# A change to a kernel

A Trainium2 kernel in raw Bass. Each change is traced through the code before it is run; then its result is given, and at the end why.

## The inputs

From the reference program:

~~~python
kernel_name = 'mk_early_fusion_embed_d1_tok_img512_r4_c27e4c'
~~~

The reference program's inputs, by name, type and shape:

~~~text
x: float32 [64, 3, 224, 224]
x_txt: int32 [64, 77]
L0_tok_W: float32 [128, 2352]
L0_tok_b: float32 [128]
L0_tok_class_token: float32 [1, 128]
L0_tok_pos_embed: float32 [65, 128]
L0_txt_p: float32 [1]
L0_attn_Wl: float32 [16, 128, 128]
L0_attn_bl: float32 [16, 128]
L0_attn_Wq: float32 [16, 128, 32]
L0_attn_Wk: float32 [16, 128, 32]
L0_attn_Wv: float32 [16, 128, 32]
L0_attn_Wo: float32 [128, 512]
L0_attn_bo: float32 [128]
L0_ffn_gate_w: float32 [16, 128]
L0_ffn_re_w1: float32 [16, 128, 512]
L0_ffn_re_b1: float32 [16, 512]
L0_ffn_re_w2: float32 [16, 512, 128]
L0_ffn_re_b2: float32 [16, 128]
L0_ffn_se_w1: float32 [2, 128, 512]
L0_ffn_se_b1: float32 [2, 512]
L0_ffn_se_w2: float32 [2, 512, 128]
L0_ffn_se_b2: float32 [2, 128]
~~~

## The kernel

This version passes the check below. Parts that the changes do not touch are left out, as marked.

~~~python
import concourse.bass as bass
from concourse import mybir
from contextlib import ExitStack
F32 = mybir.dt.float32
BF16 = mybir.dt.bfloat16
I32 = mybir.dt.int32
U32 = mybir.dt.uint32
ALU = mybir.AluOpType
ACT = mybir.ActivationFunctionType
AX = mybir.AxisListType
IMAGES, CHANNELS, SIDE = 64, 3, 224
GRID, PATCH = 8, 28
# ... lines 13 to 22 left out
MAIN = 128
TAIL = SEQ - MAIN
# ... lines 25 to 43 left out
def build(nc, x, x_txt, tok_W, tok_b, tok_cls, tok_pos, txt_p, Wl, bl, Wq, Wk, Wv, Wo, bo,
          gate_w, re_w1, re_b1, re_w2, re_b2, se_w1, se_b1, se_w2, se_b2, out):
    ctx = ExitStack()
    with ctx:
# ... lines 48 to 51 left out
        bank = [ctx.enter_context(nc.psum_tensor(f"bank{i}", [128, 512], F32)) for i in range(8)]
# ... lines 53 to 624 left out
        BLOCK = 32
        SETS, OWN = 4, 4
        xs = carve(2 * (MAIN + BLOCK)).rearrange("p (u s) -> p u s", u=2)
# ... lines 628 to 632 left out
        probs_a = [carve(OWN * MAIN) for _ in range(SETS)]
        catT = carve(SETS * SEQ).rearrange("p (r s) -> p r s", r=SETS)
        nmax_t, rsum_t, rinv_t = (carve(SETS) for _ in range(3))
        probs_t = carve(SETS * (MAIN + BLOCK)).rearrange("p (r s) -> p r s", r=SETS)
        probsT_t = carve(SETS * (MAIN + BLOCK)).rearrange("p (r s) -> p r s", r=SETS)
        q_tail = carve(HEADS * BLOCK).rearrange("p (g h s) -> p g h s", g=QUADS, h=QH)
        assert wk[0] <= 9600, wk[0]
        QZ_AT = W_ELEMS - HEADS * SEQ - HEADS * MAIN
        probs_b = [region[:, QZ_AT + r * OWN * MAIN:QZ_AT + (r + 1) * OWN * MAIN] for r in range(SETS)]
        probs = (probs_a, probs_b)
        probsT = region[:, W_ELEMS - HEADS * SEQ:].rearrange("p (r j s) -> p r j s", r=SETS, j=OWN)
        mask_main = sb("mask_main", [128, OWN, MAIN], BF16)
# ... lines 645 to 652 left out
        st_mm, maxt_done, expt_done, normt_done, tt_mm, tt_ev, tb_ev = (sem(n) for n in (
            "st_mm", "maxt_done", "expt_done", "normt_done", "tt_mm", "tt_ev", "tb_ev"))
        cat_ev, o_mm, resid = sem("cat_ev"), sem("o_mm"), sem("resid")
        rinv_done, rinvt_done = sem("rinv_done"), sem("rinvt_done")
        def at(i, u, per, c):
            return i * (2 * per) + (u * per + c)
        def head_of(r, j):
            return SETS * j + r
        def attn_masks_pool(pool):
# ... lines 662 to 664 left out
            nc.gpsimd.affine_select(out=mask_main[:, :, :], in_=mask_main[:, :, :], compare_op=ALU.is_ge, fill=MASKED,
                                    base=0, pattern=[[0, OWN], [-1, MAIN]], channel_multiplier=1).then_inc(mask_ready, 1)
            pool.wait_ge(mask_ready, 3)
            for j in range(OWN):
                for k in range(2):
                    pool.dma_start(mask_tail[j * BLOCK:j * BLOCK + TAIL, k, MAIN:SEQ],
# ... lines 671 to 678 left out
        def v_fill(pe, u):
            nc.tensor.matmul(bank[7][:, :], xs[:, u, 0:MAIN], qkv_w[:, 2, :, :], start=True, stop=True).then_inc(v_mm, 1)
        def v_tail_fill(pe, u):
            for j in range(OWN):
                last = nc.tensor.matmul(bank[6][j * BLOCK:(j + 1) * BLOCK, 0:SETS * HD], xs[:, u, MAIN:MAIN + BLOCK],
                                        qkv_w[:, 2, SETS * j:SETS * j + SETS, :], start=True, stop=True)
            last.then_inc(v_mm, 1)
        def st_fill(pe, u):
            for p in range(2):
                rows = slice(2 * HD * p, 2 * HD * p + 2 * HD)
                for k in range(2):
                    for g in range(QUADS):
                        last = nc.tensor.matmul(bank[6 + p][BLOCK * g:BLOCK * g + BLOCK, k * SEQ:(k + 1) * SEQ],
# ... lines 692 to 694 left out
        def s_fill(pe, u):
            for g in range(QUADS):
                for r in range(SETS):
                    rows = slice(HD * r, HD * r + HD)
                    last = nc.tensor.matmul(bank[r][:, g * MAIN:(g + 1) * MAIN], qk[u][rows, g, 0:MAIN],
                                            qk[u][rows, QUADS + g, 0:MAIN], start=(g == 0),
                                            stop=(g == QUADS - 1))
                    if g == QUADS - 1:
                        last.then_inc(s_mm[r], 1)
        def tt_fill(pe):
            for r in range(SETS):
                last = nc.tensor.transpose(bank[5][:, r * 128:(r + 1) * 128], probs_t[:, r, 0:MAIN], ident[:, :])
            last.then_inc(tt_mm, 1)
        def o_fill(pe):
            for r in range(SETS):
                last = nc.tensor.matmul(bank[4][:, 0:SEQ], woT[:, r, :], catT[:, r, :], start=(r == 0), stop=(r == SETS - 1))
            last.then_inc(o_mm, 1)
        def attn_pe(pe):
            pe.wait_ge(mask_dma, MASK_DMA)
            pe.wait_ge(fold_ev, FOLD_EV)
            pe.wait_ge(xs_ready, 1)
            qk_fill(pe, 0, 0)
            qk_fill(pe, 0, 1)
            pe.wait_ge(qk_ev, 1)
            qk_fill(pe, 0, 2)
            pe.wait_ge(qk_ev, 3)
            s_fill(pe, 0)
            pe.wait_ge(xs_ready, 2)
            qk_fill(pe, 1, 0)
            qk_fill(pe, 1, 1)
            pe.wait_ge(qk_ev, 4)
            qk_fill(pe, 1, 2)
            pe.wait_ge(qk_ev, 5)
            v_fill(pe, 0)
            pe.wait_ge(qk_ev, 6)
            pe.wait_ge(pad_ready, PADS)
            v_tail_fill(pe, 0)
            pe.wait_ge(v_ev, 2)
            pe.wait_ge(qt_ready, 1)
            st_fill(pe, 0)
            def image(i, u, first):
                w = 1 - u
                def t_fill(r):
                    for j in range(OWN):
                        last = nc.tensor.transpose(bank[r][:, j * MAIN:(j + 1) * MAIN],
                                                   probs[u][r][:, j * MAIN:(j + 1) * MAIN], ident[:, :])
                    last.then_inc(t_mm, 1)
                def f_tail_fill():
                    for r in range(SETS):
                        nc.tensor.matmul(bank[4 + r // 2][:, (r % 2) * SEQ:(r % 2 + 1) * SEQ], v_own[:, r, :, :],
                                         probsT_t[:, r, 0:SEQ], start=(r % 2 == 0), stop=False)
                def f_fill(r):
                    if r < 3:
                        pe.wait_ge(t_ev, at(i, u, 3, r + 1))
                    else:
                        pe.wait_ge(ta_ev, at(i, u, 1, 1))
                    settle(pe)
                    for j in range(OWN):
                        n = head_of(r, j)
                        last = nc.tensor.matmul(bank[4 + r // 2][j * HD:(j + 1) * HD, (r % 2) * SEQ:(r % 2 + 1) * SEQ],
                                                v_main[u][:, n * HD:(n + 1) * HD], probsT[:, r, j, :],
                                                start=False, stop=(r % 2 == 1))
                    last.then_inc(f_mm, 1)
                pe.wait_ge(qk_ev, at(i, u, 3, 3 + 3))
                settle(pe)
                s_fill(pe, w)
                pe.wait_ge(expt_done, at(i, u, 4, 2))
                pe.wait_ge(xs_ready, at(i, u, 1, 3))
                qk_fill(pe, u, 0)
                pe.wait_ge(expt_done, at(i, u, 4, 4))
                qk_fill(pe, u, 1)
                if not first:
                    pe.wait_ge(cat_ev, at(i, u, 2, 0))
                    o_fill(pe)
                pe.wait_ge(norm_done, at(i, u, HEADS, HEADS))
                settle(pe)
                pe.wait_ge(max_done, at(i, u, HEADS, HEADS + 2 * OWN))
                t_fill(0)
                t_fill(1)
                pe.wait_ge(normt_done, at(i, u, 4, 4))
                tt_fill(pe)
                pe.wait_ge(qk_ev, at(i, u, 3, 6 + 1))
                qk_fill(pe, u, 2)
                pe.wait_ge(max_done, at(i, u, HEADS, HEADS + HEADS))
                t_fill(2)
                pe.wait_ge(qk_ev, at(i, u, 3, 6 + 2))
                v_fill(pe, w)
                pe.wait_ge(tb_ev, at(i, u, 1, 1))
                f_tail_fill()
                pe.wait_ge(qk_ev, at(i, u, 3, 6 + 3))
                settle(pe)
                v_tail_fill(pe, w)
                pe.wait_ge(v_ev, at(i, u, 2, 1))
                f_fill(0)
                t_fill(3)
                f_fill(1)
                pe.wait_ge(v_ev, at(i, u, 2, 2 + 2))
                pe.wait_ge(qt_ready, at(i, u, 1, 2))
                settle(pe)
                st_fill(pe, w)
                f_fill(2)
                f_fill(3)
            image(0, 0, True)
            image(0, 1, False)
            with pe.Fori(1, IMAGES // 2) as i:
                for u in range(2):
                    image(i, u, False)
            pe.wait_ge(cat_ev, 2 * IMAGES)
            o_fill(pe)
        PADS = 5
        def attn_pool(pool):
            def stage(u, at_col):
                nc.gpsimd.tensor_copy(xs[:, u, 0:SEQ], xT[:, at_col]).then_inc(xs_ready, 1)
            def spread(u):
                nc.gpsimd.tensor_tensor(q_tail[:, :, :, 0:TAIL],
                                        qk[u][:, 0:QUADS, MAIN:SEQ].unsqueeze(2).to_broadcast([128, QUADS, QH, TAIL]),
                                        head_rows[:, :].unsqueeze(1).unsqueeze(3).to_broadcast([128, QUADS, QH, TAIL]), ALU.mult).then_inc(qt_ready, 1)
            def own_values():
                nc.gpsimd.tensor_tensor(v_own, v_tail.rearrange("p (r d) -> p r d", r=SETS).unsqueeze(2).to_broadcast([128, SETS, OWN, HD]),
                                        head_rows[:, :].unsqueeze(1).unsqueeze(3).to_broadcast([128, SETS, OWN, HD]),
                                        ALU.mult).then_inc(vo_ready, 1)
            def norm_tail():
                for r in range(SETS):
                    nc.gpsimd.tensor_scalar(probs_t[:, r, 0:SEQ], probs_t[:, r, 0:SEQ], rinv_t[:, r:r + 1], 0.0,
                                            ALU.mult, ALU.add).then_inc(normt_done, 1)
            def norm(v, r):
                for j in range(OWN):
                    n = OWN * r + j
                    p = probs[v][r][:, j * MAIN:(j + 1) * MAIN]
                    nc.gpsimd.tensor_scalar(p, p, rinv[:, n:n + 1], 0.0, ALU.mult, ALU.add).then_inc(norm_done, 1)
            nc.gpsimd.memset(xT[:, TOKENS:], 0.0).then_inc(pad_ready, 1)
            pool.wait_ge(norm1.done, norm1.over)
            stage(0, slice(0, SEQ))
            stage(1, slice(SEQ, 2 * SEQ))
            nc.gpsimd.memset(xs[:, :, SEQ:], 0.0).then_inc(pad_ready, 1)
            nc.gpsimd.memset(q_tail[:, :, :, TAIL:], 0.0).then_inc(pad_ready, 1)
            nc.gpsimd.memset(probsT_t[:, :, 0:MAIN], 0.0).then_inc(pad_ready, 1)
            nc.gpsimd.memset(probs_t[:, :, SEQ:], 0.0).then_inc(pad_ready, 1)
            pool.wait_ge(dve_const, SETUP_ROWS)
            pool.wait_ge(pad_ready, PADS)
            def image(i, u, head):
                w = 1 - u
                if not head:
                    pool.wait_ge(rinvt_done, at(i, u, 1, 1))
                    settle(pool)
                    norm_tail()
                    pool.wait_ge(st_mm, at(i, u, 2, 2))
                    settle(pool)
                pool.wait_ge(qk_ev, at(i, u, 3, 3 + 2))
                settle(pool)
                spread(w)
                for r in range(SETS - 1):
                    pool.wait_ge(rinv_done, at(i, u, SETS, SETS + r + 1))
                    settle(pool)
                    norm(w, r)
                pool.wait_ge(v_mm, at(i, u, 2, 2 + 2))
                settle(pool)
                stage(w, bass.ds(i * (2 * SEQ) + (u + 3) * SEQ, SEQ))
                pool.wait_ge(v_ev, at(i, u, 2, 2 + 2))
                settle(pool)
                own_values()
                pool.wait_ge(rinv_done, at(i, u, SETS, SETS + SETS))
                settle(pool)
                norm(w, SETS - 1)
            image(-1, 1, True)
            with pool.Fori(0, IMAGES // 2) as i:
                for u in range(2):
                    image(i, u, False)
        def attn_act(act):
            def v_evac(u):
                nc.scalar.copy(v_main[u], bank[7][:, :]).then_inc(v_ev, 1)
            def v_tail_evac():
                nc.scalar.copy(v_tail, bank[6][:, 0:SETS * HD]).then_inc(v_ev, 1)
            def tail_exps(p):
                for k in range(2):
                    r = 2 * p + k
                    nc.scalar.activation(probs_t[:, r, 0:SEQ], probs_t[:, r, 0:SEQ], ACT.Exp, bias=nmax_t[:, r:r + 1],
                                         scale=-1.0, accum_out=rsum_t[:, r:r + 1]).then_inc(expt_done, 1)
            def image(i, u, head):
                w = 1 - u
                def exps(r):
                    for j in range(OWN):
                        n = OWN * r + j
                        p = probs[w][r][:, j * MAIN:(j + 1) * MAIN]
                        act.wait_ge(max_done, at(i, u, HEADS, HEADS + n + 1))
                        nc.scalar.activation(p, p, ACT.Exp, bias=nmax[:, n:n + 1], scale=-1.0,
                                             accum_out=rsum[:, n:n + 1]).then_inc(exp_done, 1)
                exps(0)
                exps(1)
                exps(2)
                act.wait_ge(v_mm, at(i, u, 2, 2 + 1))
                v_evac(w)
                exps(3)
                act.wait_ge(v_mm, at(i, u, 2, 2 + 2))
                v_tail_evac()
                if head:
                    act.wait_ge(pad_ready, PADS)
                else:
                    act.wait_ge(t_mm, at(i, u, SETS, SETS))
                    nc.scalar.copy(probsT[:, SETS - 1, :, 0:MAIN],
                                   bank[SETS - 1][:, :].rearrange("p (j s) -> p j s", j=OWN)).then_inc(ta_ev, 1)
                for p in range(2):
                    act.wait_ge(maxt_done, at(i, u, SETS, SETS + 2 * p + 2))
                    tail_exps(p)
                if not head:
                    act.wait_ge(f_mm, at(i, u, SETS, SETS))
                    for p in range(2):
                        nc.scalar.copy(catT[:, 2 * p:2 * p + 2, :],
                                       bank[4 + p][:, 0:2 * SEQ].rearrange("p (r s) -> p r s", r=2)).then_inc(cat_ev, 1)
            image(-1, 1, True)
            with act.Fori(0, IMAGES // 2) as i:
                for u in range(2):
                    image(i, u, False)
        def attn_dve(dve):
            dve.sem_inc(resid, 1)
            def qk_evac(u, j):
                n = min(3, 8 - 3 * j)
                nc.vector.tensor_tensor(qk[u][:, 3 * j:3 * j + n, :],
                                        bank[6 + j % 2][:, 0:n * SEQ].rearrange("p (k s) -> p k s", k=n),
                                        qkv_b[:, 3 * j:3 * j + n].unsqueeze(2).to_broadcast([128, n, SEQ]),
                                        ALU.add).then_inc(qk_ev, 1)
            def tail_maxes(p):
                settle(dve)
                for k in range(2):
                    r = 2 * p + k
                    nc.vector.tensor_tensor_reduce(probs_t[:, r, 0:SEQ], bank[6 + p][:, k * SEQ:(k + 1) * SEQ], mask_tail[:, k, :],
                                                   -1.0, 3.0e38, ALU.add, ALU.min, accum_out=nmax_t[:, r:r + 1]).then_inc(maxt_done, 1)
            def tail_inverse():
                nc.vector.reciprocal(rinv_t, rsum_t).then_inc(rinvt_done, 1)
            for j in range(3):
                dve.wait_ge(qk_mm, j + 1)
                qk_evac(0, j)
            def image(i, u, head, first):
                w = 1 - u
                def mask_maxes(r):
                    dve.wait_ge(s_mm[r], at(i, u, 1, 2))
                    settle(dve)
                    for j in range(OWN):
                        n = OWN * r + j
                        nc.vector.tensor_tensor_reduce(probs[w][r][:, j * MAIN:(j + 1) * MAIN], bank[r][:, j * MAIN:(j + 1) * MAIN],
                                                       mask_main[:, 0, :], -1.0, 3.0e38, ALU.add, ALU.min,
                                                       accum_out=nmax[:, n:n + 1]).then_inc(max_done, 1)
                def inverse(r):
                    dve.wait_ge(exp_done, at(i, u, HEADS, HEADS + OWN * r + OWN))
                    nc.vector.reciprocal(rinv[:, OWN * r:OWN * r + OWN], rsum[:, OWN * r:OWN * r + OWN]).then_inc(rinv_done, 1)
                def later_qk(j):
                    dve.wait_ge(qk_mm, at(i, u, 3, 6 + j + 1))
                    qk_evac(u, j)
                def t_evac(r):
                    dve.wait_ge(t_mm, at(i, u, SETS, r + 1))
                    nc.vector.tensor_copy(probsT[:, r, :, 0:MAIN], bank[r][:, :].rearrange("p (j s) -> p j s", j=OWN)).then_inc(t_ev, 1)
                mask_maxes(0)
                if not head:
                    dve.wait_ge(expt_done, at(i, u, 4, 4))
                    tail_inverse()
                mask_maxes(1)
                later_qk(0)
                mask_maxes(2)
                later_qk(1)
                mask_maxes(3)
                if not head:
                    if not first:
                        dve.wait_ge(o_mm, at(i, u, 1, 0))
# ... lines 958 to 971 stand in the diff
                    t_evac(2)
                inverse(2)
                if not head:
                    dve.wait_ge(norm_done, at(i, u, HEADS, HEADS))
                inverse(3)
                for p in range(2):
                    dve.wait_ge(st_mm, at(i, u, 2, 2 + p + 1))
                    tail_maxes(p)
            image(-1, 1, True, False)
            image(0, 0, False, True)
            image(0, 1, False, False)
            with dve.Fori(1, IMAGES // 2) as i:
                for u in range(2):
                    image(i, u, False, False)
            dve.wait_ge(o_mm, IMAGES)
            here = hT[:, (IMAGES - 1) * SEQ:IMAGES * SEQ]
            nc.vector.scalar_tensor_tensor(here, bank[4][:, 0:SEQ], out_b[:, :], here, ALU.add, ALU.add).then_inc(resid, 1)
        expert_w = region[:, :].rearrange("p (e w) -> p e w", w=EW)
        LATE = QZ_AT // EW
        early_w, late_w = sem("early_w"), sem("late_w")
        EARLY_W, LATE_W = 32 * LATE, 32 * (ALL_EXPERTS - LATE)
        def w1_blocks(w, k):
            return w[:, k * 128:(k + 1) * 128]
        def w2_blocks(w, k):
            return w[:, HIDDEN + k * 128:HIDDEN + (k + 1) * 128]
        def weights_sp(sp):
            sp.wait_ge(piece_mm, RING + PIECES * TURNS_1)
            sp.wait_ge(fold_mm, QUADS + 3)
            fill_sp(sp)
            for e in range(ALL_EXPERTS):
                if e == LATE:
                    sp.wait_ge(o_mm, IMAGES)
                got = early_w if e < LATE else late_w
                w1, w2 = (se_w1[e, :, :], se_w2[e, :, :]) if e < SHARED else (re_w1[e - SHARED, :, :], re_w2[e - SHARED, :, :])
                sp.dma_start(expert_w[:, e, 0:HIDDEN], w1).then_inc(got, 16)
                sp.dma_start(expert_w[:, e, HIDDEN:2 * HIDDEN].rearrange("p (k h) -> p k h", k=FB),
                             w2.rearrange("(k p) h -> p k h", p=128)).then_inc(got, 16)
        GT = 4
        GROUPS = DISPATCHED // GT
        GTOK = GT * 128
        GE = GT * EXPERTS
        KEEP = DISPATCHED * EXPERTS + DISPATCHED * TOPK + 2 * LISTED + 3 * EXPERTS + 128
        wk[0] = 9600 - KEEP
        combine = carve(DISPATCHED * EXPERTS).rearrange("p (t e) -> p t e", e=EXPERTS)
        row_of = carve(DISPATCHED * TOPK).rearrange("p (t k) -> p t k", k=TOPK)
        expert_of = carve(LISTED).bitcast(I32)
        slot_of = carve(LISTED).bitcast(I32)
        e_iota, first_slot, next_slot = (carve(EXPERTS) for _ in range(3))
        before = carve(64).bitcast(BF16)
        ones_b = carve(64).bitcast(BF16)
        assert wk[0] <= 9600, wk[0]
        wk[0] = 0
        xg = [carve(GTOK) for _ in range(2)]
        act_s = [carve(FB * PASS).rearrange("p (k s) -> p k s", k=FB) for _ in range(SHARED)]
        stats6 = carve(GT * 6).rearrange("p (t c) -> p t c", c=6)
        meanvar = carve(GT * 2).rearrange("p (t c) -> p t c", c=2)
        var_e, half_y = carve(GT), carve(GT)
        rstd = [carve(GT) for _ in range(2)]
        shift = [carve(GT) for _ in range(2)]
        logits = carve(GE).rearrange("p (t e) -> p t e", e=EXPERTS)
        row1, row2 = carve(GT), carve(GT)
        top_v = carve(GT * 8).rearrange("p (t k) -> p t k", k=8)
        top_i = carve(GT * 8).rearrange("p (t k) -> p t k", k=8).bitcast(U32)
        top_f = carve(GT * TOPK).rearrange("p (t k) -> p t k", k=TOPK)
        top_e = carve(GT * TOPK).rearrange("p (t k) -> p t k", k=TOPK)
        hit = carve(TOPK * GE).rearrange("p (t k e) -> p t k e", k=TOPK, e=EXPERTS)
        picked = carve(TOPK * GE).rearrange("p (t k e) -> p t k e", k=TOPK, e=EXPERTS)
        chosen = carve(GE // 2).bitcast(BF16)
        slots = carve(GE).rearrange("p (t e) -> p t e", e=EXPERTS)
        slot_f = carve(GT * TOPK).rearrange("p (t k) -> p t k", k=TOPK)
        SENDS = 3
        send_to = [carve(GT * TOPK).bitcast(U32).rearrange("p (t k) -> p t k", k=TOPK) for _ in range(SENDS)]
        LC = -(-LISTED // 128)
        tile_iota = carve(LC)
        beyond = carve(LC * EXPERTS).rearrange("p (c e) -> p c e", e=EXPERTS)
        list_col = carve(2 * LC).rearrange("p (k c) -> p k c", c=LC)
        first_add = carve(LC)
        tiles_f, last_tile, jump, n_rows = (carve(EXPERTS) for _ in range(4))
        n_up, n_shift = (carve(EXPERTS).bitcast(I32) for _ in range(2))
        assert wk[0] <= 9600 - KEEP, (wk[0], 9600 - KEEP)
# ... lines 1052 to 1646 left out
~~~

## The check

Each version is built for the chip and then run in the instruction-level simulator with its race detector on. The run must end, and the outputs must be finite and agree with the reference within bounds. A version can fail by a data race, a semaphore race, a deadlock, NaN or inf, wrong values, a read of memory that it has not written, or a refusal by the build. The simulator fills memory that was never written with NaN and refuses most reads of bytes that still belong to an earlier tile.

## Change 1, to the kernel above

~~~diff
--- before.py
+++ after.py
@@ -958,14 +958,14 @@
                         here = hT[:, bass.ds(i * (2 * SEQ) + (u - 1) * SEQ, SEQ)]
                         nc.vector.scalar_tensor_tensor(here, bank[4][:, 0:SEQ], out_b[:, :], here, ALU.add, ALU.add).then_inc(resid, 1)
                     t_evac(0)
+                    dve.wait_ge(normt_done, at(i, u, 4, 4))
+                    nc.vector.transpose(probsT_t[:, :, MAIN:MAIN + BLOCK], probs_t[:, :, MAIN:MAIN + BLOCK]).then_inc(tb_ev, 1)
                 inverse(0)
                 if not head:
                     t_evac(1)
                     dve.wait_ge(tt_mm, at(i, u, 1, 1))
                     nc.vector.tensor_copy(probsT[:, :, :, MAIN:SEQ],
                                           bank[5][:, :].rearrange("p (r j s) -> p r j s", r=SETS, j=OWN)[:, :, :, 0:TAIL]).then_inc(tt_ev, 1)
-                    dve.wait_ge(tt_ev, at(i, u, 1, 1))
-                    nc.vector.transpose(probsT_t[:, :, MAIN:MAIN + BLOCK], probs_t[:, :, MAIN:MAIN + BLOCK]).then_inc(tb_ev, 1)
                 inverse(1)
                 later_qk(2)
                 if not head:
~~~

### Trace

1. The diff, hunk by hunk.
 - Added after `t_evac(0)`: `dve.wait_ge(normt_done, at(i, u, 4, 4))`, then the DVE transpose of `probs_t[:, :, MAIN:MAIN + BLOCK]` into the same columns of `probsT_t`, incrementing `tb_ev`.
 - Removed after the `bank[5]` copy into `probsT[:, :, :, MAIN:SEQ]`: `dve.wait_ge(tt_ev, at(i, u, 1, 1))` and that same transpose. No shape, buffer or tile size changes.

2. Does the new wait have a reachable value? `at(0, 0, 4, 4)` is 4, `at(0, 1, 4, 4)` is 8, and `at(31, 1, 4, 4)` is 31*8+4+4 = 256. Pool's `norm_tail()` adds four per non-head image, 64 images, so 256 in all. The line sits at the indent of `t_evac(0)`, inside `if not head`, so the head image never meets it. The counts agree.

3. Could the earlier position close a cycle? `norm_tail` waits for `rinvt_done`, from `tail_inverse()`, which DVE issues after `mask_maxes(0)`, well before the new line. To reach it, Pool must finish the previous image's `norm(w, SETS - 1)`, which needs that image's `inverse(3)`, also earlier on DVE. PE already waits for the same `normt_done` count before `tt_fill`. No cycle.

4. Are the transpose's operands ready and free? Columns 128 to SEQ of `probs_t` come from `norm_tail`, covered directly by `normt_done`; the padding memset precedes Pool's loop. In `probsT_t`, the previous reader is the previous image's `f_tail_fill`. DVE has passed `t_mm` from this image's `t_fill(0)`, later on PE, and the Trainium skill's TensorE page states that matmuls complete in program order. That overwrite is ordered.

5. What did the old position give PE? Formerly the chain was: copy from `bank[5]`, `tt_ev`, DVE wait on `tt_ev`, transpose, `tb_ev`, then PE's `pe.wait_ge(tb_ev, at(i, u, 1, 1))`. Thus `tb_ev` also meant that `bank[5]` had been read. After the change `tb_ev` means that `probsT_t` is written, not that `bank[5]` has been read.

6. Who writes `bank[5]` after that wait? `f_tail_fill` writes `bank[4 + r // 2][:, ...]`: r = 0, 1 go to `bank[4]`, r = 2, 3 to `bank[5]`, with `start=(r % 2 == 0)`. So r = 2 starts overwriting `bank[5]`, where `tt_fill` left four 128-column transposes. Columns from 0 of that bank are among those that the DVE copy takes.

7. Does another PE wait stand between `tt_fill` and `f_tail_fill` that implies the copy? In order: `qk_ev` at 6+1 is `later_qk(0)`; `max_done` at HEADS+HEADS is `mask_maxes(3)`; `qk_ev` at 6+2 is `later_qk(1)`; then `tb_ev`. All are issued on DVE ahead of the copy. `later_qk(2)` comes after the copy, but its count 6+3 is waited for only after `f_tail_fill`. Nothing remains.

8. First trip, i = 0, u = 0. DVE: `t_evac(0)` at `t_mm` 1, `normt_done` 4, transpose, `tb_ev` 1, then `inverse(0)`, `t_evac(1)`, wait `tt_mm` 1, copy out of `bank[5]`. PE: `tt_fill` raises `tt_mm` to 1, then `qk_fill(u, 2)`, `t_fill(2)`, `v_fill`, `tb_ev >= 1` already met, `f_tail_fill`. The PE write and the DVE read have no edge between them. A middle image, i = 16, u = 1, with `tb_ev` 34, and the last, i = 31, u = 1, with 64, have the same shape.

9. Even if the copy usually finishes sooner, the order is missing. The Trainium skill's PSUM page says a TensorE write and a VectorE read in one bank and quadrant at once is a collision that the hardware does not arbitrate.

10. Does the read of `probsT[:, 0, :, MAIN:SEQ]` in `f_fill(0)` suffer too? Before it PE passes `qk_ev` 6+3, from a DVE instruction later than the copy. This indirect cover stands in for the lost chain, whose `tt_ev` wait made completion explicit. It is secondary to step 8.

11. Weighing: the counts, progress and transpose operands hold. The unordered pair on `bank[5]`, DVE copy against PE `f_tail_fill`, exists from the first full image on every schedule, while wrong values would depend on timing. The forecast is a data race reported on that bank.

Verdict before the run: it fails with a data race (chance of passing: 4 in 100).

### Result

The version failed with a data race.

~~~text
PsumBankConflict: PSUM bank conflict (core 0): PE WRITE(bank5) and the earlier DVE READ(bank5) both use PSUM bank 5, partitions 0-31, and nothing orders them: the earlier instruction is DVE instruction #474 and engine PE is only synchronized with DVE instructions through #471.
Prior Instruction I-4061 : DVE TensorCopy wait:S[tt_mm]>=1 out=[dt.float32@region_set+16360:[[18504, 128], [142, 16], [1, 14]]] in=[dt.float32@bank5_set:[[512, 128], [32, 16], [1, 14]]]  update:S[tt_ev]++1
Current Instruction I-7558 :  PE Matmult out=[dt.float32@bank5_set:[[512, 128], [1, 142]]] in=[dt.float32@work_set+7892:[[9600, 128], [1, 142]], dt.float32@work_set+4000:[[9600, 128], [1, 128]]] start_tensor_calc=True stop_tensor_calc=False tile_size=(128, 128) tile_position=(0, 0) 
  Fil
~~~

## Trying a fix

Step 8 found it: PE's `f_tail_fill` write to `bank5` is ordered only through DVE #471, while the `TensorCopy` reading it is #474. PE needs that copy's `tt_ev` before the fill; waiting there keeps the transpose early and also covers step 10's `probsT` read.

~~~diff
--- before.py
+++ after.py
@@ -781,4 +781,5 @@
                 v_fill(pe, w)
                 pe.wait_ge(tb_ev, at(i, u, 1, 1))
+                pe.wait_ge(tt_ev, at(i, u, 1, 1))
                 f_tail_fill()
                 pe.wait_ge(qk_ev, at(i, u, 3, 6 + 3))
~~~

`tt_ev` rises once per full image, so `at(i, u, 1, 1)` runs from 1 to 64 and matches. The copy needs `tt_mm`, raised earlier on PE, and PE waited behind the same copy before the change, so no cycle appears. The next `tt_ev` increment follows the next `tt_mm`, hence this wait. A second hidden race around the earlier transpose is the remaining risk, and a small one. Chance of passing: 93 in 100.

The patched version passed the check.

The run confirms that the direct `tt_ev` wait cures the fault in the simulator; the patched version was not run on a chip. The transpose keeps its early place. Given up is any overlap of `f_tail_fill` with the `bank[5]` copy. Its matmuls for r = 2 and r = 3 need that; those for r = 0 and r = 1 write `bank[4]` and are held by the same wait although the copy does not touch their bank. By the `tt_ev` wait the fill starts no earlier than the copy's end, as in the kernel before the change.

## Why change 1 failed

The deciding rule is in the message and the PSUM page: a bank and quadrant shared by two engines must be ordered. Before the change the DVE order copy, `tt_ev` wait, transpose made `tb_ev` stand for the copy as well. A chip is exposed too, depending on timing: that page says the hardware raises an error and colliding reads return wrong data. No chip run is shown.

The trace in hindsight. The forecast was right, by the real cause. Steps 5 to 7 decided it, and they hold. Step 7's "Nothing remains" covers the printed waits, since the body of `qk_fill` is left out; the message's "only synchronized with DVE instructions through #471" settles that doubt. Step 8's "already met" is not assured, since no printed wait puts the transpose before PE reaches its `tb_ev` wait; the missing edge does not depend on it. Step 10's side question on `probsT` named no fault, and the patched version's direct `tt_ev` wait precedes `f_fill(0)` as well.

To carry over. When an instruction that raises a semaphore is moved ahead of another on its engine, list what the semaphore's waiters had been relying on through the old order, here a PSUM bank's read-out before PE rewrites that bank, and check that another wait still covers it.
